# A change to a kernel

A Trainium2 kernel in raw Bass. Each change is traced through the code before it is run; then its result is given, and at the end why.

## The inputs

From the reference program:

~~~python
kernel_name = 'mk_gnn_resnorm_d4_gnn_r16_0c8bf1'
~~~

The reference program's inputs, by name, type and shape:

~~~text
x: float32 [6250, 256]
src: int32 [106250]
dst: int32 [106250]
edge_weight: float32 [106250]
L0_gnn_weight: float32 [256, 256]
L0_gnn_attn_l: float32 [4, 64]
L0_gnn_attn_r: float32 [4, 64]
L1_gnn_W: float32 [256, 256]
L2_gnn_W1: float32 [256, 256]
L2_gnn_b1: float32 [256]
L2_gnn_W2: float32 [256, 256]
L2_gnn_b2: float32 [256]
L3_gnn_W: float32 [256, 256]
~~~

## The kernel

This version passes the check below. Parts that the changes do not touch are left out, as marked.

~~~python
from contextlib import ExitStack
import concourse.bass as bass
from concourse import mybir
F32 = mybir.dt.float32
F32R = mybir.dt.float32r
BF16 = mybir.dt.bfloat16
I32 = mybir.dt.int32
U32 = mybir.dt.uint32
ALU = mybir.AluOpType
ACT = mybir.ActivationFunctionType
AX = mybir.AxisListType
N, D, E = 6250, 256, 106250
P = 128
NBK = 49
LAST = N - (NBK - 1) * P
# ... lines 16 to 42 left out
GROUPS = [0, 7, 14, 21, 28, 35, 42, 46, 49]
NGRP = len(GROUPS) - 1
# ... lines 45 to 50 left out
EARLY_AT = ((7, 14, 18), (20, 32, 34), (33, 39, 44), (34, 44, None), (39, None, None))
AMONG = {28 + 10 * x // 7: x for x in range(14)}
NRAW, SCALE_AT = 5, 38
NSG, PB_ = 13, 7
M0, NMP = 18, 6
MERGED = range(M0, M0 + NMP)
MB0, MB1 = 2 * M0, 2 * (M0 + NMP)
# ... lines 58 to 63 stand in the diff
KEYS_AT = 11
NAW, NR = 4, 3
FILL_C = 1
TW = 4
TG = [range(c, min(c + TW, NC)) for c in range(0, NC, TW)]
HEAD = (0, 1, 2, 5, 6, 3, 4)
HEAD_BLOCKS = [PB_ * i + j for i in HEAD for j in range(PB_)]
HEAD_PARTS = [range(0, 4), range(4, PB_)]
NHEAD = 2 * len(HEAD)
class Lane:
    def __init__(self, e):
        self.e, self.past = e, {}
    def wait_ge(self, sem, value):
        if value > self.past.get(sem, 0):
            self.past[sem] = value
            self.e.wait_ge(sem, value)
def rows_of(b):
    return LAST if b == NBK - 1 else P
def group(g):
    return slice(GROUPS[g], GROUPS[g + 1])
def by_due(steps):
    return sorted(steps, key=lambda x: x[0])
def follow_first(groups, blocks_before):
# ... lines 87 to 94 left out
    groups = list(groups)
# ... lines 96 to 100 left out
    for n, g in enumerate(groups):
        blocks = list(range(GROUPS[g], GROUPS[g + 1]))
# ... lines 103 to 120 left out
    for at_, b in ready:
        k = max(at_, k)
# ... lines 123 to 125 left out
    return by_due(V_), by_due(S_), by_due(T_)
EARLY = len(EARLY_AT)
LATE = range(GROUPS[EARLY], NBK)
BEHIND = [g for g, at_ in enumerate(EARLY_AT) if at_[2] is None]
SHARED = list(range(GROUPS[BEHIND[0]], NBK))[1::2]
def follow_late():
# ... lines 132 to 169 left out
    for _, g in waiting:
        norm(g)
    k = 0
    for at_, b in ready:
        k = max(at_, k)
# ... lines 175 to 180 left out
    return by_due(V_), by_due(S_), by_due(T_)
# ... lines 182 to 184 left out
def first_early():
    out = [[] for _ in range(NBK)]
# ... lines 187 to 197 left out
def first_order():
# ... lines 199 to 208 left out
    for _, (kind, b, *_) in FIRST[EARLY][2]:
# ... lines 210 to 230 left out
PACE = pace()
# ... lines 232 to 247 left out
    done = [(NC * (b + 1), b) for b in range(chunks_of(p) // NC)]
    for i in range(NBK - chunks_of(p) // NC):
        done.append((min(k for k in range(chunks_of(p) + 1) if dense_of(p, k) >= NBK * (i + 1)), NB0[p] + i))
    return sorted(done)
ORDER = {0: list(range(NBK)), **{p: [b for _, b in complete(p)] for p in (1, 2, 3)}}
PLACE = {p: {b: i for i, b in enumerate(order)} for p, order in ORDER.items()}
def follow_pass(p):
    V_, S_, T_ = [], [], []
    for k, b in complete(p):
# ... lines 257 to 265 left out
        elif p == 1:
            for at_, name in ((0, "wsum"), (0, "wmask"), (0, "wdeg"), (0, "sum"), (1, "stat"), (2, "aggr"), (3, "vpe"), (5, "newton0"),
                              (6, "newton1"), (7, "newton2"), (8, "newton3"), (9, "nmr"), (9, "d2")):
                if name != "wsum" or b in D1:
                    V_.append((k + at_, (name, b)))
# ... lines 271 to 322 left out
CHUNKS4 = merged_chunks()
USES4 = [(n_, s_, c) for n_, uses in enumerate(CHUNKS4) for s_, c in uses]
LAST_USE4 = [max(u for u, x in enumerate(USES4) if x[0] == n_) for n_ in range(len(CHUNKS4))]
DENSE4 = [s_ for g in KEPT for s_ in range(4 * g, min(4 * g + 4, NBK))]
def build_steps():
    V_, S_, T_ = [], [], []
    for i, b in enumerate(BORDER):
# ... lines 330 to 342 left out
        for x, j in enumerate(places):
            at_ = int(PACE[i] + x * (PACE[i + 1] - PACE[i]) / len(places))
# ... lines 345 to 416 left out
def general(nc, ctx, a, out, XS, TAB, settled):
# ... lines 418 to 437 left out
    s_gv, s_gp, s_ga, s_gi, s_gd, s_gz, s_gq, s_gs, s_go = (
        ctx.enter_context(nc.semaphore(f"s_g_{n}")) for n in ("v", "p", "a", "i", "d", "z", "q", "s", "o"))
# ... lines 440 to 442 left out
    pe0, n_ = {}, 2
# ... lines 444 to 448 left out
    at = {}
    part = lambda j: GP[j // 2][:, (j % 2) * D:(j % 2 + 1) * D]
    scale = {1: gd[0], 2: gd[1], 3: gd[1], 4: gd[2]}
    def vector(e):
        n = [0]
        def done(ins, name=None):
            ins.then_inc(s_gv, 1)
            n[0] += 1
            if name is not None:
                at[name] = n[0]
# ... lines 459 to 462 left out
        for s_, v in settled():
# ... lines 464 to 480 left out
        def sums(item, key, idx, weighted, take):
            for g, blocks in enumerate(groups):
                step(e.tensor_scalar, gkg[:, :], key[:, :], float(-g * GB * P), None, ALU.add, name=(item, g))
                base, p0 = n[0], pe0[item] + g * (EC + 1) + 1
                with e.Fori(0, EC) as i:
                    e.wait_ge(s_gp, i + p0)
                    e.tensor_copy(gkc[:, :], gkg[:, bass.ds(i, 1)]).then_inc(s_gv, 1)
                    e.tensor_copy(gR[:, 1:2], gw[:, bass.ds(i, 1)]).then_inc(s_gv, 1)
                    e.tensor_copy(gic[:, :], idx[:, bass.ds(i, 1)]).then_inc(s_gv, 1)
# ... lines 490 to 605 left out
    def gpsimd(e):
# ... lines 607 to 610 left out
        for q in (1, 2, 3, 4):
            e.wait_ge(s_gs, 16 * NBK * q)
            e.wait_ge(s_gz, 16 * 4)
            for g in range(len(groups)):
                base = at[("sum", q), g]
                with e.Fori(0, EC) as i:
# ... lines 617 to 619 left out
                    e.indirect_dma_start(gG[:, :], None, TAB[q],
                                         bass.IndirectOffsetOnAxis(ap=gic[:, 0:1], axis=0)).then_inc(s_gg[q], 16)
    def sync(e):
        def dma(dst, src, s_):
            e.dma_start(dst, src).then_inc(s_, 16)
        e.wait_ge(s_gv, at["begin"])
        for t_, n_ in ((gki[0], "dst"), (gki[1], "src"), (gw, "edge_weight")):
# ... lines 627 to 630 left out
        for t_, n_ in zip(gW, ("L1_gnn_W", "L2_gnn_W1", "L2_gnn_W2", "L3_gnn_W")):
            dma(t_[:, :, :], a[n_].rearrange("(t p) d -> p t d", p=P), s_gd)
        for t_, n_ in zip(gb, ("L2_gnn_b1", "L2_gnn_b2")):
# ... lines 634 to 645 left out
def program(nc, a, out):
    dr = lambda n, s, d=F32: nc.dram_tensor(n, s, d, kind="Internal").ap()
    TAB = [None] + [dr(f"T{i}", (N + 1, D)) for i in range(1, 5)]
    XS = dr("XS", (P, NBK * D))
    AT = dr("AT", (NSG, P, NBK * 512), BF16)
    AT0 = dr("AT0", (P, NBK * 512))
    AW = dr("AW", (NDW, P, 2 * NPR * P))
    with ExitStack() as ctx:
        flag = ctx.enter_context(nc.sbuf_tensor("flag", [1, 1], I32))
# ... lines 655 to 663 left out
        X = sb("X", [P, NBK, D])
# ... lines 665 to 681 left out
        br = [sb(f"br{i}", [P, PB_, 512], BF16) for i in range(3)]
# ... lines 683 to 785 left out
        key4, idx4 = sb("key4", [P, NMP, 2, SELF + 1]), sb("idx4", [P, NMP, 2, NCOL + NOWN], U32)
# ... lines 787 to 793 left out
        G4 = sb("G4", [P, NG4, D])
# ... lines 795 to 816 left out
        s_v = sem("s_v")
        at = {}
        s_io, s_tr, s_xt, s_pj, s_ev = sem("s_io"), sem("s_tr"), sem("s_xt"), sem("s_pj"), sem("s_ev")
# ... lines 820 to 825 left out
        s_wg, s_kw, s_wc, s_dn, s_lo, s_hi = (sem(n_) for n_ in ("s_wg", "s_kw", "s_wc", "s_dn", "s_lo", "s_hi"))
        s_ap, s_wp = [sem(f"s_ap{i}") for i in range(4)], [sem(f"s_wp{i}") for i in range(3)]
        s_af = [sem(f"s_af{i}") for i in range(2)]
        s_el, s_e4 = [sem(f"s_el{i}") for i in range(4)], sem("s_e4")
        s_la = [sem(f"s_la{i}") for i in range(NAW)]
        s_t2 = [sem(f"s_t2{i}") for i in range(2)]
        s_t3, s_h3 = [sem(f"s_t3{i}") for i in range(2)], [sem(f"s_h3{i}") for i in range(8)]
        s_dgs, s_sq3, s_bad, s_w4, s_wt = sem("s_dgs"), sem("s_sq3"), sem("s_bad"), sem("s_w4"), sem("s_wt")
        s_cv, s_ca, s_p4, s_ld = sem("s_cv"), sem("s_ca"), sem("s_p4"), [sem(f"s_ld{i}") for i in range(3)]
        s_rk2, s_rw4, s_m4 = sem("s_rk2"), sem("s_rw4"), sem("s_m4")
        s_t4 = [sem(f"s_t4{i}") for i in range(4)]
        s_g4 = [sem(f"s_g4{i}") for i in range(NG4)]
        s_tb1, s_sc = sem("s_tb1"), sem("s_sc")
        s_g = [sem(f"s_g{i}") for i in range(NG)]
        s_xs, s_out = sem("s_xs"), sem("s_out")
# ... lines 841 to 853 left out
        def project_at(p, i):
            return NBK + (p - 1) * NBK + i
        def project_of(p, b):
            return PRODUCT0["table", b] if p == 1 else project_at(p, PLACE[p - 1][b])
# ... lines 858 to 878 left out
        def fills():
            return [(kind, i, m_) for i, b in enumerate(BORDER) for m_ in range(NSG)
# ... lines 881 to 887 left out
        def kept(kind, i, m_):
            if kind == "keepc":
                return s_kc, counted_before(i) * NSG + m_ + 1
            return (s_ar, i * NKEPT + KEPT.index(m_) + 1) if kind == "keep" else (s_kw, weighed_before(i) * NSG + m_ + 1)
# ... lines 892 to 895 left out
        def read_through(w):
# ... lines 897 to 903 left out
            for i in range(3):
                w.wait_ge(s_wp[i], 16 * len(range(i, NSG, 3)))
        def built(w):
# ... lines 907 to 910 left out
            for i in range(3):
                w.wait_ge(s_wp[i], 16 * len(range(i, NDW * NSG, 3)))
# ... lines 913 to 922 left out
        def rows_there(w, p, b):
            if p == 2:
                w.wait_ge(s_h3[b // 7 if b < NBK - 1 else 7], 16)
            else:
                w.wait_ge(s_ev, project_of(3, b) + 1)
        def rows_in(p):
            return H if p == 2 else H4
        def read_before(j):
            return (s_e4, NHEAD - 2 + 2 * j) if j < 2 else (s_p4, j - 1)
# ... lines 932 to 936 left out
        def normalized(p, i):
            if p == 0 and i in SHARED:
                return s_ng, SHARED.index(i) + 1
            if p == 4:
                i = ORDER4.index(i)
            return s_nm, {0: 0, 1: 1, 3: 2, 4: 3}[p] * NBK + i + 1 - sum(b <= i or p > 0 for b in SHARED)
        PIECES = [(g, i) for g in KEPT[1:] for i in range(PB_)]
        wide = lambda g: 512 if g < NSG - 1 else P
        blocks_of = lambda g: range(4 * g, min(4 * g + 4, NBK))
        SIX = [PR, PC, PB[0], PB[1], PA[0], PA[1]]
        bank4 = lambda s_: (PT, PH)[s_ % 2] if MB0 <= s_ < MB1 else SIX[DENSE4.index(s_) % 6]
        PIECE0 = [sum(PB_ * len(blocks_of(g)) for g, _ in PIECES[:j]) for j in range(len(PIECES) + 1)]
        first_piece = lambda g: PIECE0[PIECES.index((g, 0))]
        behind_group = lambda g: PIECE0[PIECES.index((g, PB_ - 1)) + 1]
        pitch = (PIECE0[-1] - 36) / len(USES4)
        use_at = lambda u: 8 + u * pitch
        def closings():
# ... lines 954 to 961 stand in the diff
        CLOSE4 = closings()
        CLOSED4 = {s_: at_ for at_, s_ in CLOSE4}
        FINISH4 = [(at_, g) for at_, g in by_due([(max(CLOSED4[s_] for s_ in blocks_of(g)) + 3, g) for g in range(NSG)])]
        NORMAL4 = by_due([(at_ + 6 + 2 * i, s_) for at_, g in FINISH4 for i, s_ in enumerate(blocks_of(g))])
        ORDER4 = [s_ for _, s_ in NORMAL4]
        def vector(e):
            w = Lane(e)
            n = [0]
            def done(ins, name=None):
                ins.then_inc(s_v, 1)
                n[0] += 1
                if name is not None:
                    at[name] = n[0]
                return n[0]
            def after(*names):
                for name in names:
                    w.wait_ge(s_v, at[name])
# ... lines 979 to 990 left out
            done(e.memset(X[96:128, NBK - 1, :], 0.0), "z_x")
# ... lines 992 to 1005 left out
            done(e.tensor_scalar(off98[:, :], pid[:, :], float(NBK) - 0.5, float(HC * P), ALU.is_ge, ALU.mult), "off98")
# ... lines 1007 to 1013 left out
            done(e.tensor_scalar(thr[:, :], pid[:, :], float(NBK) - 0.5, float(-P * NBK), ALU.is_ge, ALU.mult), "thr0")
            after("thr0")
            done(e.scalar_tensor_tensor(out=thr[:, :], in0=pid[:, :], scalar=float(P), in1=thr[:, :], op0=ALU.mult, op1=ALU.add), "thr")
# ... lines 1017 to 1019 left out
            done(e.tensor_scalar(o98[0:98, :], row98[0:98, :], float(EC), float(E - EC), ALU.mult, ALU.min), "o98")
# ... lines 1021 to 1025 left out
            for t in range(2):
                for col, vec in ((256, atr), (260, atl)):
# ... lines 1028 to 1030 left out
                    done(e.tensor_reduce(W0[:, t, col:col + 4], heads(wtmp[:, :]), AX.X, ALU.add), "wa")
# ... lines 1032 to 1054 left out
            done(e.scalar_tensor_tensor(out=prefix[:, :], in0=turns_, scalar=float(NPOS), in1=apart, op0=ALU.mult, op1=ALU.is_equal), "pr2")
            after("pr2")
            done(e.scalar_tensor_tensor(out=prefix[:, :], in0=apart, scalar=float(TW * NPOS), in1=prefix[:, :], op0=ALU.is_gt, op1=ALU.mult),
                 "prefix")
            done(e.tensor_scalar(apartT, iot[:, 0:TC], pid[:, 0:1], float(TC), ALU.subtract, ALU.add), "pt0")
# ... lines 1060 to 1064 left out
            done(e.scalar_tensor_tensor(out=prefixT[:, :], in0=turnsT, scalar=float(NMP), in1=apartT, op0=ALU.mult, op1=ALU.is_equal), "pt3")
            after("pt3")
            done(e.scalar_tensor_tensor(out=prefixT[:, :], in0=apartT, scalar=float(TC), in1=prefixT[:, :], op0=ALU.is_gt, op1=ALU.mult),
# ... lines 1068 to 1074 left out
            done(e.tensor_scalar(st98[0:98, :], part[0:98, :], o98[0:98, 0:1], float(E - SPAN), ALU.add, ALU.min), "st98")
            after("st98", "off98")
            done(e.tensor_tensor(sti[0:98, :], st98[0:98, :], off98[0:98, :], ALU.add), "sti")
            def soft(g, i):
# ... lines 1079 to 1084 left out
                if i == 0:
                    w.wait_ge(s_ev, PRODUCT0["rows", s7.stop - 1] + 1)
                    done(e.scalar_tensor_tensor(out=A_, in0=B_, scalar=0.01, in1=B_, op0=ALU.mult, op1=ALU.max), ("soft", g, 0))
                elif i == 1:
                    done(e.tensor_reduce(amx[:, s7], A_, AX.X, ALU.max), ("soft", g, 1))
                elif i == 2:
                    done(e.tensor_tensor(B_, A_, bc(amx), ALU.subtract), ("soft", g, 2))
                elif i == 3:
                    w.wait_ge(s_ex, g + 1)
                    done(e.tensor_reduce(asum[:, s7], A_, AX.X, ALU.add), ("soft", g, 3))
# ... lines 1095 to 1110 left out
            def statistics(p, kind, b):
                if kind == "stat":
                    after(("sum", p, b))
                    done(e.bn_stats(st[:, b, :], X[:, b, :]), ("stat", p, b))
# ... lines 1115 to 1117 left out
            def marks(part_):
                t0, owns = ti[:, :, :], slice(MB0, MB1)
                gm = topA[:, :, :]
                if part_ == 0:
# ... lines 1122 to 1124 left out
                    done(e.tensor_scalar(gm, cell[:, :, :], float(M0 - 64) - 0.5, None, ALU.is_ge), "gm0")
                    done(e.tensor_scalar(t0, idx[:, :, :].bitcast(I32), 7, None, ALU.logical_shift_right), "tp0")
                    after("gm0")
                    done(e.scalar_tensor_tensor(out=gm, in0=cell[:, :, :], scalar=float(M0 + NMP - 64) - 0.5, in1=gm, op0=ALU.is_lt, op1=ALU.mult), "gm1")
# ... lines 1129 to 1135 left out
                else:
# ... lines 1137 to 1139 left out
                    done(e.tensor_reduce(edges4[:, :], gm.rearrange("p b c -> p (b c)"), AX.X, ALU.add), "edges4")
                    after("tp2")
                    done(e.scalar_tensor_tensor(out=gm, in0=gm, scalar=float(P - 1), in1=t0, op0=ALU.mult, op1=ALU.mult), "topA")
# ... lines 1143 to 1145 left out
            def first(step):
# ... lines 1147 to 1157 left out
                elif kind == "mix":
# ... lines 1159 to 1161 left out
                    done(e.tensor_reduce(hb[b % 3][:, 0:64], H[:, b, :].rearrange("p (h d) -> p d h", h=4), AX.X, ALU.add), ("mix", b))
                elif kind == "sum":
                    w.wait_ge(l_x[b // 6], 16)
                    after(("mix", b))
                    done(e.tensor_tensor(heads(X[:, b, :]), heads(X[:, b, :]),
# ... lines 1167 to 1169 left out
            def early_group(g, part):
                for _, step in FIRST[g][0][(slice(0, 3), slice(3, -5), slice(-5, None))[part]]:
# ... lines 1172 to 1198 left out
            done(e.tensor_reduce(tot[:, :], vm, AX.X, ALU.add), "tot")
# ... lines 1200 to 1227 left out
            def digit_sums(r):
# ... lines 1229 to 1235 left out
                done(e.tensor_reduce(dsum[0:96, DB * r:DB * (r + 1), :], m6[0:96, :, :].rearrange("p b (a i) -> p b a i", i=6),
                                     AX.X, ALU.add), "dsum")
# ... lines 1238 to 1252 left out
            done(e.tensor_scalar(ok[:, 0:1], PR[:, 0:1], float(E), None, ALU.is_equal), "ok0")
# ... lines 1254 to 1266 left out
            for _, step in FIRST[EARLY][0][:16]:
                first(step)
            early_group(4, 2)
            for _, step in FIRST[EARLY][0][16:]:
# ... lines 1271 to 1285 left out
            def follow(p, step):
# ... lines 1287 to 1294 left out
                if kind == "wsum":
                    sums_there(b)
                    done(e.tensor_reduce(weights, PT[:, D:D + 3], AX.X, ALU.add), ("wsum", b))
# ... lines 1298 to 1326 left out
                elif kind == "sum" and p == 3:
                    after(("rest", 3, b) if b < NB0[3] else ("bias", b))
                    done(e.scalar_tensor_tensor(out=X[:, b, :], in0=hbi, scalar=0.0, in1=X[:, b, :],
                                                op0=ALU.max, op1=ALU.add), ("sum", 3, b))
                elif kind == "sum":
                    w.wait_ge(s_xs, 16 * NGRP)
                    done(e.scalar_tensor_tensor(out=X[:, b, :], in0=sums(p, b), scalar=d1[:, sl], in1=X[:, b, :],
# ... lines 1334 to 1339 left out
                elif kind.startswith("newton"):
                    w.wait_ge(s_sq, NGRP + (0 if p == 1 else NBK) + i + 1)
# ... lines 1342 to 1348 left out
            def onehot(p, k):
# ... lines 1350 to 1357 left out
                if p > 1:
                    slot, _ = gather_of(pass_gather(p, k))
# ... lines 1360 to 1376 left out
            def merge(i):
# ... lines 1378 to 1386 left out
                own4 = lambda t4, h_: t4[:, :, h_, NCOL:NCOL + NOWN].rearrange("p g (b c) -> p g b c", c=2)
# ... lines 1388 to 1402 left out
                elif i == 2:
                    done(e.tensor_tensor(own4(idx4, 0), own6(okey), own6(othere), ALU.mult))
# ... lines 1405 to 1407 left out
                elif x == 1:
                    done(e.scalar_tensor_tensor(out=t_, in0=src_, scalar=float(1 - P * h), in1=mine, op0=ALU.add, op1=ALU.mult))
                    done(e.scalar_tensor_tensor(out=okey, in0=osrc, scalar=float(1 - P * h), in1=omine, op0=ALU.add, op1=ALU.mult))
                elif x == 2:
                    done(e.scalar_tensor_tensor(out=key4[:, :, h, 0:NCOL], in0=t_[:, :, 0:NBK + 1:2], scalar=-1.0, in1=t_[:, :, 1:NBK + 1:2],
                                                op0=ALU.add, op1=ALU.add))
                    done(e.tensor_scalar(own4(key4, h), own6(okey), -1.0, None, ALU.add))
                elif x == 3:
                    done(e.tensor_tensor(t_, row, mine, ALU.mult))
                    done(e.tensor_tensor(both[:, :, 0:NCOL], mine[:, :, 0:NBK + 1:2], mine[:, :, 1:NBK + 1:2], ALU.max))
                elif x == 4:
                    done(e.tensor_tensor(idx4[:, :, h, 0:NCOL], t_[:, :, 0:NBK + 1:2], t_[:, :, 1:NBK + 1:2], ALU.add))
# ... lines 1420 to 1425 stand in the diff
                kind = step[0]
                i = step[1] if len(step) > 1 else 0
                if kind == "low":
                    low(i)
                    return
                if kind == "lanes":
                    w.wait_ge(s_dgs, NDEG)
                    done(e.tensor_copy(iot4[:, :], iot[:, :]), "lanes")
# ... lines 1434 to 1438 left out
                elif kind == "pieces":
                    sets = (wD[:, NBW:NBK, :], slice(0, NDW)), (wD[:, D1[0]:D1[-1] + 1:D1[1] - D1[0], :], slice(NDW, len(PW)))
                    for s_, (w_, at_) in enumerate(sets):
                        done(e.tensor_copy(payw[:, at_, 0, :], w_), ("piece0", s_))
                    for s_, (w_, at_) in enumerate(sets):
                        after(("piece0", s_))
                        done(e.tensor_tensor(wrest[:, at_, :], w_, payw[:, at_, 0, :], ALU.subtract), ("rest0", s_))
                    for s_, (w_, at_) in enumerate(sets):
                        after(("rest0", s_))
                        done(e.tensor_copy(payw[:, at_, 1, :], wrest[:, at_, :]), ("piece1", s_))
                    for s_, (w_, at_) in enumerate(sets):
                        after(("piece1", s_))
                        done(e.tensor_tensor(wrest[:, at_, :], wrest[:, at_, :], payw[:, at_, 1, :], ALU.subtract), ("rest1", s_))
                    for s_, (w_, at_) in enumerate(sets):
                        after(("rest1", s_))
                        done(e.tensor_copy(payw[:, at_, 2, :], wrest[:, at_, :]), "piece2")
# ... lines 1455 to 1484 left out
                elif kind == "pack":
# ... lines 1486 to 1488 left out
                    done(e.tensor_reduce(slot0[:, :], sel[:, :, :], AX.X, ALU.add), ("pack", i))
# ... lines 1490 to 1568 left out
                else:
# ... lines 1570 to 1577 left out
                    done(e.tensor_copy(flag[:, :], ok[0:1, 0:1]), "flag")
            def low(q):
                b = HEAD_BLOCKS[q]
                i = PLACE[3][b]
                w.wait_ge(s_hi, q + 1)
                w.wait_ge(s_t4[i % 4], 16 * (i // 4 + 1))
                e.tensor_tensor(HH[:, 0, b, :], H[:, b, :], HH[:, 1, b, :].bitcast(F32), ALU.subtract).then_inc(s_lo, 1)
# ... lines 1585 to 1604 left out
            at["all"] = n[0]
# ... lines 1606 to 1608 left out
            def cast(j, part_):
                g, i = PIECES[j]
                w.wait_ge(s_ld[j % 3], 16 * (j // 3 + 1))
                w.wait_ge(*read_before(j))
                b0, b1_ = CAST_PARTS[part_]
                ins = e.tensor_copy(cr[(j + 1) % 2][:, b0:b1_, 0:wide(g)], br[j % 3][:, b0:b1_, 0:wide(g)])
                if b1_ == PB_:
                    ins.then_inc(s_cv, 1)
            def close(s):
                ps = bank4(s)
                if s in DENSE4:
                    g = s // 4
                    w.wait_ge(s_e4, NHEAD)
                    w.wait_ge(s_p4, PIECES.index((g, PB_ - 1)) + 1 if g else 0)
                else:
                    w.wait_ge(s_m4, max(u for u, x in enumerate(USES4) if MB0 + x[1] == s) + 1)
                done(e.scalar_tensor_tensor(out=X[:, s, :], in0=ps[:, 0:D], scalar=d3[:, s:s + 1], in1=X[:, s, :],
                                            op0=ALU.mult, op1=ALU.add))
                w.wait_ge(s_v, n[0])
                done(e.scalar_tensor_tensor(out=X[:, s, :], in0=ps[:, D:2 * D], scalar=d3[:, s:s + 1], in1=X[:, s, :],
# ... lines 1629 to 1632 left out
            def finish(f):
                g = FINISH4[f][1]
                s_ = slice(4 * g, min(4 * g + 4, NBK))
                after(*(("aggr", 4, s) for s in blocks_of(g)))
                done(e.tensor_scalar(q2[:, s_, 0], mv[:, s_, 1], EPS, None, ALU.add), ("vpe", 4, g))
            def roots(f):
                g = FINISH4[f][1]
                s_ = slice(4 * g, min(4 * g + 4, NBK))
                w.wait_ge(s_sq, NGRP + 2 * NBK + f + 1)
# ... lines 1642 to 1646 left out
            def hot4(u):
                n_, s_, c = USES4[u]
                w.wait_ge(s_m4, u - NM4 + 1)
                done(e.tensor_scalar(Mr4[u % NM4][:, :], iot4[:, :], key4[:, s_ // 2, s_ % 2, c:c + 1], None, ALU.is_equal), ("M4", u))
            def low4(n_):
                both = R[n_ % NR4]
                w.wait_ge(s_rw4, n_ + 1)
                done(e.tensor_tensor(both[:, D:2 * D], G4[:, n_ % NG4, :], both[:, 0:D].bitcast(F32), ALU.subtract), ("low4", n_))
            def last_pass():
                steps = [(PIECE0[j - 1] + 0.8 + (PIECE0[j] - PIECE0[j - 1]) * 0.21 * part_ if j else -2.0, cast, j, part_) for j in range(0, len(PIECES), 2) for part_ in range(3)]
                steps += [(at_, close, s_) for at_, s_ in CLOSE4]
                steps += [(at_ + 0.2, measure, s_) for at_, s_ in CLOSE4]
                steps += [(at_, finish, f) for f, (at_, _) in enumerate(FINISH4)]
                steps += [(at_ + 2, roots, f) for f, (at_, _) in enumerate(FINISH4)]
                steps += [(use_at(u - NM4) + 1.0, hot4, u) for u in range(len(USES4))]
# ... lines 1662 to 1672 stand in the diff
                e.dma_start(dst, src).then_inc(s_, 16)
            dma(W0[:, :, 0:D], a["L0_gnn_weight"].rearrange("(t p) d -> p t d", p=P), L["w0"])
            dma(atl[:, :], a["L0_gnn_attn_l"].rearrange("(o h) d -> o (h d)", o=1).to_broadcast([P, D]), L["atl"])
            dma(atr[:, :], a["L0_gnn_attn_r"].rearrange("(o h) d -> o (h d)", o=1).to_broadcast([P, D]), L["atr"])
            for t_, n_, s_ in ((W1, "L1_gnn_W", "W1"), (W2, "L2_gnn_W1", "W2"), (W3, "L2_gnn_W2", "W3"), (W4r, "L3_gnn_W", "W4")):
                dma(t_[:, :, :], a[n_].rearrange("(t p) d -> p t d", p=P), L[s_])
            dma(b1[:, :], a["L2_gnn_b1"].rearrange("(o d) -> o d", o=1).to_broadcast([P, D]), L["b1"])
# ... lines 1680 to 1684 left out
            def rows(b):
                w.wait_ge(s_pj, PRODUCT0["rows", b] + 1)
                e.copy(H[:, b, :], PB[b % 2][:, 0:D])
                e.copy(alb[:, b, :], PB[b % 2][:, D:D + 4]).then_inc(s_ev, 1)
            def table(p, b):
                i = PLACE[p - 1][b]
                w.wait_ge(s_pj, project_of(p, b) + 1)
                if p == 1 and b < NRAW:
                    w.wait_ge(s_v, at["mix", b])
                    e.copy(H[:, b, :], projected(p, b)[:, 0:D]).then_inc(s_ev, 1)
# ... lines 1695 to 1711 left out
                e.activation(rows_, projected(p, b)[:, 0:D], ACT.Copy, scale=d_[:, b:b + 1]).then_inc(s_ev, 1)
                if p == 4:
                    w.wait_ge(s_ev, project_at(p, i) + 1)
                    w.wait_ge(s_t4[i % 4], 16 * (i // 4))
                    dma(TAB[4][b * P:b * P + rows_of(b), :], H[0:rows_of(b), b, :], s_t4[i % 4])
            def normalize(p, b, name):
                w.wait_ge(s_v, at["nmr", p, name])
                e.activation(X[:, b, :], X[:, b, :], ACT.Identity, bias=nmr[:, b:b + 1], scale=rstd[:, b, 0:1]).then_inc(s_nm, 1)
            def first(step):
# ... lines 1721 to 1732 left out
                elif kind == "scale":
                    w.wait_ge(s_v, at["d1"])
                    w.wait_ge(s_ev, project_of(1, b) + 1)
# ... lines 1736 to 1772 left out
            def weight_columns(i):
                w.wait_ge(s_v, at["wn", 5])
                w.wait_ge(s_mm, COLUMNS[i][-1] - NG + 1)
                for ks in runs_of(COLUMNS[i]):
                    slot, _ = gather_of(pass_gather(1, ks[0]))
# ... lines 1778 to 1780 left out
            def weighted_rows(p, k):
# ... lines 1782 to 1785 left out
                if m < MOFF[2] + NR:
                    w.wait_ge(s_pj, project_at(2, NBK))
                e.activation(R[m % NR][:, 0:D], G[slot][:, 0:D], ACT.Copy, scale=wD[:, k // NC, k % NC:k % NC + 1]).then_inc(s_rw, 1)
            def high(q):
# ... lines 1790 to 1792 left out
                w.wait_ge(s_ev, project_of(4, b) + 1)
                e.copy(HH[:, 1, b, :], H[:, b, :]).then_inc(s_hi, 1)
            def behind_(step):
# ... lines 1796 to 1840 left out
                elif step[0] == "keep":
                    i, m_ = step[1], step[2]
                    n_ = i * (NKEPT - 1) + KEPT.index(m_) - 1
                    wid = 512 if m_ < NSG - 1 else D
# ... lines 1845 to 1851 left out
                elif step[0] == "keepc":
                    i, m_ = step[1], step[2]
                    wid = 512 if m_ < NSG - 1 else P
# ... lines 1855 to 1857 left out
                elif step[0] == "cast1":
                    m_, n_ = step[2], step[1] * NC1 + step[2]
                    wid = 512 if m_ < NSG - 1 else P
# ... lines 1861 to 1863 left out
                elif step[0] == "keepw":
                    i, m_ = step[1], step[2]
                    n_ = weighed_before(i) * NSG + m_
                    wid = 512 if m_ < NSG - 1 else D
# ... lines 1868 to 1894 left out
            for _, step in FIRST[EARLY][1]:
# ... lines 1896 to 1905 left out
            def cast(j, part_):
                g, i = PIECES[j]
                w.wait_ge(s_ld[j % 3], 16 * (j // 3 + 1))
                w.wait_ge(*read_before(j))
                b0, b1_ = CAST_PARTS[part_]
                ins = e.copy(cr[(j + 1) % 2][:, b0:b1_, 0:wide(g)], br[j % 3][:, b0:b1_, 0:wide(g)])
                if b1_ == PB_:
                    ins.then_inc(s_ca, 1)
# ... lines 1914 to 1920 left out
            def rows4_(n_):
                w.wait_ge(s_g4[n_ % NG4], 16 * (n_ // NG4 + 1))
                w.wait_ge(s_m4, LAST_USE4[n_ - NR4] + 1 if n_ >= NR4 else 0)
                if n_ < NR4:
                    w.wait_ge(s_mm, MOFF[4])
                e.copy(R[n_ % NR4][:, 0:D], G4[:, n_ % NG4, :]).then_inc(s_rw4, 1)
            def last_pass():
                steps = [(PIECE0[j - 1] + 0.8 + (PIECE0[j] - PIECE0[j - 1]) * 0.21 * part_, cast, j, part_) for j in range(1, len(PIECES), 2) for part_ in range(3)]
# ... lines 1929 to 1941 stand in the diff
                w.wait_ge(s_xt, i - 1 if i < turn_at(2, 0) else i)
                if i >= turn_at(2, 0):
                    w.wait_ge(s_w4, 1)
                if i == turn_at(3, 0):
                    w.wait_ge(s_ev, project_at(2, NBK))
                pt = turns(i)
                e.transpose(pt[:, 0:P], src[:, 0:P], ident[:, :])
                e.transpose(pt[:, P:2 * P], src[:, P:2 * P], ident[:, :]).then_inc(s_tr, 1)
            def first_rows(b):
# ... lines 1951 to 1953 left out
                if b >= 2:
                    w.wait_ge(s_ev, PRODUCT0["rows", b - 2] + 1)
# ... lines 1956 to 1960 left out
            def multiply(p, b, Wt):
                w.wait_ge(s_xt, turn_of(p, b) + 1)
                if p == 1 and b >= 2:
                    w.wait_ge(s_ev, project_of(p, b - 2) + 1)
                elif p == 1:
                    w.wait_ge(s_v, at["wn", 5])
                elif p > 1:
                    w.wait_ge(s_ev, project_of(p, b))
# ... lines 1969 to 2000 left out
            def follow(p, step):
                kind, b = step
                if kind == "turn":
                    if p == 2:
                        w.wait_ge(s_hid, PLACE[2][b] + 1)
                    else:
                        w.wait_ge(*normalized(p, PLACE[p][b]))
                    turn(turn_of(p + 1, b), hb[PLACE[2][b] % 3] if p == 2 else X[:, b, :])
# ... lines 2009 to 2038 left out
            def behind_(step):
# ... lines 2040 to 2044 left out
                if kind == "head":
                    head(i)
# ... lines 2047 to 2098 left out
                elif kind == "count":
# ... lines 2100 to 2104 left out
                    if j == 0 and d:
                        w.wait_ge(s_ev, project_of(2, D1[d - 1]) + 1)
# ... lines 2107 to 2149 left out
            def unit(p, u):
# ... lines 2151 to 2154 left out
                if s_ == 0:
# ... lines 2156 to 2159 left out
                    else:
                        w.wait_ge(s_ar, NBK * NKEPT)
                        w.wait_ge(s_kw, NDW * NSG)
                        w.wait_ge(s_kc, len(D1) * NSG)
# ... lines 2164 to 2168 left out
            def head(n):
                i, part = HEAD[n // 2], HEAD_PARTS[n % 2]
                counts, loaded, value = head_place(n)
                if n == 0:
                    w.wait_ge(s_v, max(at["flag"], at["bias", NBK - 1], at["bias", NBK - 2]))
                w.wait_ge(loaded, value)
                w.wait_ge(s_lo, n // 2 * PB_ + part[-1] + 1)
                for bb in part:
                    for s in range(4):
                        ins = e.matmul(SIX[s][:, :], cr[counts][:, bb, s * P:(s + 1) * P], HH[:, :, i * PB_ + bb, :],
                                       start=n == 0 and bb == 0, stop=n == NHEAD - 1 and bb == PB_ - 1)
                ins.then_inc(s_e4, 1)
            def aggregate(p):
                other = behind(p, 2)
                end = chunks_of(p)
                for k in range(end):
# ... lines 2185 to 2194 left out
                    if c == 0 and b >= 2:
                        if p > 1:
                            w.wait_ge(s_v, at["rest", p, b - 2])
                        else:
                            w.wait_ge(s_ev, project_of(2, GB1[b - 2]) + 1)
                    if c == 0 and b < 2 and p == 2:
                        w.wait_ge(s_ev, project_at(2, NBK))
# ... lines 2202 to 2204 left out
                    if c == 0 and p == 1 and b < 2:
                        w.wait_ge(s_ev, project_of(1, NBK - 1) + 1)
# ... lines 2207 to 2220 left out
                for step in due(FOLLOW[p][2], end, end):
                    if p == 3 and step == ("turn", ORDER[3][-1]):
                        for n in range(3, 5):
                            head(n)
                    follow(p, step)
            for _, step in FIRST[EARLY][2]:
# ... lines 2227 to 2238 left out
            for n in range(5, NHEAD - 4):
                head(n)
            def use4(u):
                n_, s_, c = USES4[u]
                first = u == min(x for x, y in enumerate(USES4) if y[1] == s_)
                last_ = u == max(x for x, y in enumerate(USES4) if y[1] == s_)
                w.wait_ge(s_v, max(at["M4", u], at["low4", n_]))
                if first and s_ >= 2:
                    w.wait_ge(s_v, at["sum", 4, MB0 + s_ - 2])
                rows_ = HH[:, :, MB0 + s_, :] if c == SELF else R[n_ % NR4][:, :]
                e.matmul(bank4(MB0 + s_)[:, :], Mr4[u % NM4][:, :], rows_, start=first, stop=last_).then_inc(s_m4, 1)
            def piece(j, uses):
                g, i = PIECES[j]
                w.wait_ge(s_cv if j % 2 == 0 else s_ca, j // 2 + 1)
                d = PIECE0[j]
                for s in blocks_of(g):
                    q = DENSE4.index(s)
                    if i == 0 and q >= 6:
                        w.wait_ge(s_v, at["sum", 4, DENSE4[q - 6]])
                    for bb in range(PB_):
                        b = i * PB_ + bb
                        while uses and use_at(uses[0]) <= d:
                            use4(uses.pop(0))
                        ins = e.matmul(bank4(s)[:, :], cr[(j + 1) % 2][:, bb, (s % 4) * P:(s % 4 + 1) * P], HH[:, :, b, :],
# ... lines 2263 to 2281 stand in the diff
                                                      allow_small_or_imprecise_dtypes=True).then_inc(s_io, 1)
            io(iot[:, :], [[1, P]])
            io(pid[:, :], [[1, 1]], cm=1)
            io(base128[:, :], [[P, NBK]])
            io(irep16[:, :, :], [[1, 16], [0, 6]])
            io(apart, [[1, NC * NPOS]], base=TW * NPOS, cm=-1)
            w.wait_ge(s_v, at["srcN"])
            def rows(i):
                slot, _ = gather_of(i)
                if i >= NG:
                    slot_free(w, i)
                ids = (dstN, srcN)[i % 2]
                e.indirect_dma_start(G[slot][:, 0:D], None, a["x"],
                                     bass.IndirectOffsetOnAxis(ap=ids[:, i // 2:i // 2 + 1], axis=0)).then_inc(s_g[slot], 16)
            for b in range(NBK):
                if b == ROW_AT:
                    w.wait_ge(s_v, at["rowi"])
                    e.indirect_dma_start(keyi[0:98, :], None, a["dst"].rearrange("(n o) -> n o", o=1),
                                         bass.IndirectOffsetOnAxis(ap=rowi[0:98, 0:1], axis=0)).then_inc(L["row"], 16)
                if b == WINDOW_AT:
                    w.wait_ge(s_v, at["sti"])
                    for t_, n_ in ((KD, "dst"), (KS, "src"), (KW, "edge_weight")):
                        e.indirect_dma_start(t_, None, a[n_].rearrange("(n o) -> n o", o=1),
                                             bass.IndirectOffsetOnAxis(ap=sti[0:98, 0:1], axis=0)).then_inc(L["win"], 16)
# ... lines 2306 to 2319 left out
            for b in SHARED:
                w.wait_ge(s_v, at["nmr", 0, GROUPS[GROUP_OF[b]]])
                e.tensor_scalar(X[:, b, :], X[:, b, :], rstd[:, b, 0:1], nmr[:, b:b + 1], ALU.mult, ALU.add).then_inc(s_ng, 1)
            def aggregate(p):
                if p == 1:
                    w.wait_ge(s_tb1, NBK * 16)
                else:
                    stored = s_t2 if p == 2 else s_t3
                    w.wait_ge(stored[0], 16 * ((NBK + 1) // 2))
                    w.wait_ge(stored[1], 16 * (NBK // 2))
                for k in range(chunks_of(p)):
                    slot, _ = gather_of(pass_gather(p, k))
                    slot_free(w, pass_gather(p, k))
                    e.indirect_dma_start(G[slot][:, 0:D], None, TAB[p][0:N, :],
                                         bass.IndirectOffsetOnAxis(ap=idx[:, block_of(p, k), k % NC:k % NC + 1], axis=0)).then_inc(s_g[slot], 16)
                    if p == 2 and k == 8:
                        w.wait_ge(s_v, at["pad"])
# ... lines 2337 to 2354 stand in the diff
                e.dma_start(dst, src).then_inc(s_, 16)
            w.wait_ge(s_v, at["z_nodes"])
            for i, (n_, s_) in enumerate((("dst", "dN"), ("src", "sN"))):
                dma(nodes[0:48, i, :], a[n_][0:48 * P].rearrange("(b p) -> b p", p=P), L[s_])
                dma(nodes[48:49, i, 0:LAST], a[n_][48 * P:N].rearrange("(o p) -> o p", o=1), L[s_ + "t"])
            dma(fst[0:127, :], a["dst"][0:127 * EC].rearrange("(p c) -> p c", c=EC)[:, 0:2], L["dst0"])
            dma(fst[127:128, :], a["dst"][127 * EC:127 * EC + 2].rearrange("(p c) -> p c", p=1), L["dst1"])
            w.wait_ge(s_v, at["z_x"])
            for i in range(8):
                dma(X[:, 6 * i:6 * i + 6, :], a["x"][6 * i * P:(6 * i + 6) * P, :].rearrange("(b p) d -> p b d", p=P), l_x[i])
            dma(X[0:LAST, 48, :], a["x"][48 * P:N, :], l_x[8])
            def store(p, b):
                r, i = rows_of(b), PLACE[p - 1][b]
                w.wait_ge(s_ev, project_of(p, b) + 1)
                if p == 1:
                    w.wait_ge(s_sc, min(b + 1, NRAW))
                    dma(TAB[p][b * P:b * P + r, :], H[0:r, b, :], s_tb1)
                elif p == 2:
                    dma(TAB[p][b * P:b * P + r, :], tst[0:r, i % 2, :], s_t2[i % 2])
                else:
                    dma(TAB[p][b * P:b * P + r, :], H4[0:r, b, :], s_t3[i % 2])
            def keep(kind, i, m_):
                b = BORDER[i]
                wid = 512 if m_ < NSG - 1 else D
                w.wait_ge(*kept(kind, i, m_))
                if kind == "keep":
# ... lines 2381 to 2384 left out
                    dma(AT[m_, :, b * 512:b * 512 + wid], atp[n_ % 4][:, 0:wid], s_ap[n_ % 4])
                else:
                    n_ = weighed_before(i) * NSG + m_
# ... lines 2388 to 2413 left out
            for b in range(NBK):
                store(1, b)
                if b + 1 in GROUPS:
                    g = GROUP_OF[b]
                    dma(XS[:, GROUPS[g] * D:GROUPS[g + 1] * D], X[:, group(g), :].rearrange("p b d -> p (b d)"), s_xs)
            blocks_in = lambda r: range(7 * r, min(7 * r + 7, NBK - 1)) if r < 7 else [NBK - 1]
            def rows_back(r, table):
                if r < 7:
                    n_ = len(blocks_in(r))
                    dma(H[:, 7 * r:7 * r + n_, :], table[7 * r * P:(7 * r + n_) * P, :].rearrange("(b p) d -> p b d", p=P), s_h3[r])
                else:
                    dma(H[0:LAST, NBK - 1, :], table[(NBK - 1) * P:N, :], s_h3[r])
            def reload2(r):
# ... lines 2427 to 2431 left out
                rows_back(r, TAB[2])
# ... lines 2433 to 2435 left out
            for _, (do, *args) in by_due(stores(1) + [(d + 1, (keep, *s_)) for d, s_ in BUILD[1] if s_[0] in ("keep", "keepw")]
                                         + [(BUILD[1][-1][0] + 2 if n_ < NAW - 1 else chunks_of(1), s_) for n_, (_, s_) in enumerate(loads(2)[:NAW])]
                                         + [(reload_at[r], (reload2, r)) for r in range(6)]):
                do(*args)
# ... lines 2440 to 2442 left out
            for _, (do, *args) in by_due(loads(2)[NAW:] + [(6, (sources,)), (10, (second_bias,))] + stores(2) + [(min(d, chunks_of(2) - 1), s_) for d, s_ in at_once]):
                do(*args)
            for _, (do, *args) in loads(3)[7:]:
                do(*args)
            def load_head(n):
                b0, part = HEAD[n // 2] * PB_, HEAD_PARTS[n % 2]
                counts, loaded, _ = head_place(n)
                dma(cr[counts][:, part[0]:part[-1] + 1, :].bitcast(F32),
                    AT0[:, (b0 + part[0]) * 512:(b0 + part[-1] + 1) * 512].rearrange("p (b c) -> p b c", c=512), loaded)
            w.wait_ge(s_dn, DN0[4])
            for n in range(NHEAD - 4):
                if n in (6, 7):
                    w.wait_ge(s_mm, MOFF[4])
# ... lines 2456 to 2484 stand in the diff
        whole.close()
# ... lines 2486 to 2492 stand in the diff
        block.scalar(scalar)
        block.tensor(tensor)
        block.gpsimd(gpsimd)
        block.sync(sync)
def kernel(**inputs):
    import numpy as np
    import concourse.bacc as bacc
# ... lines 2500 to 2506 left out
    out = nc.dram_tensor("out_0", (N, D), F32, kind="ExternalOutput").ap()
# ... lines 2508 to 2510 left out
~~~

## The check

Each version is built for the chip and then run in the instruction-level simulator with its race detector on. The run must end, and the outputs must be finite and agree with the reference within bounds. A version can fail by a data race, a semaphore race, a deadlock, NaN or inf, wrong values, a read of memory that it has not written, or a refusal by the build. The simulator fills memory that was never written with NaN and refuses most reads of bytes that still belong to an earlier tile.

## Change 1, to the kernel above

~~~diff
--- before.py
+++ after.py
@@ -58,6 +58,7 @@
 KEPT = [m_ for m_ in range(NSG) if 2 * m_ not in MERGED]
 NKEPT = len(KEPT)
 NCOL, NOWN = 25, 4
+TAIL4 = 8
 NG4, NM4, NR4 = 7, 3, 3
 SELF = NCOL + NOWN
 CAST_PARTS = [(0, 3), (3, 5), (5, 7)]
@@ -954,8 +955,7 @@
             out = []
             for g in KEPT:
                 at_ = behind_group(g) if g else 0
-                apart_ = 12 if g == NSG - 2 else 28
-                out += [(at_ + 0.7 + (0.05 * i if i < 2 else apart_ * (i - 1)), s_) for i, s_ in enumerate(blocks_of(g))]
+                out += [(at_ + 0.7 + (0.05 * i if i < 2 else 28 * (i - 1)), s_) for i, s_ in enumerate(blocks_of(g))]
             for s_ in range(MB0, MB1):
                 out.append((use_at(max(u for u, x in enumerate(USES4) if MB0 + x[1] == s_)) + 1.2, s_))
             return by_due(out)
@@ -1420,6 +1420,7 @@
                     done(e.tensor_reduce(bad4[:, h:h + 1], both[:, :, 0:NCOL], AX.XY, ALU.add))
                 elif h == 1:
                     done(e.tensor_tensor(bad4[:, 0:1], bad4[:, 0:1], bad4[:, 1:2], ALU.add))
+                    done(e.tensor_scalar(idx4[:, :, :, :], idx4[:, :, :, :], float(N - 1), 0.0, ALU.min, ALU.max))
                     w.wait_ge(s_v, n[0])
                     done(e.tensor_tensor(bad4[:, 2:3], edges4[:, :], bad4[:, 0:1], ALU.subtract), "bad4")
             def behind_(step):
@@ -1662,11 +1663,11 @@
                 steps += [(use_at(LAST_USE4[n_ - NR4] if n_ >= NR4 else n_ - 8) + 2.0, low4, n_) for n_ in range(len(CHUNKS4))]
                 for _, do, *x in by_due(steps):
                     do(*x)
-            after("flag", "lanes")
+            after("lanes")
+            last_pass()
+            after("flag")
             with e.If(e.value_load(flag[0:1, 0:1], min_val=0, max_val=1) < 1):
                 general_vector(e)
-            with e.Else():
-                last_pass()
         def scalar(e):
             w = Lane(e)
             def dma(dst, src, s_):
@@ -1929,13 +1930,20 @@
                 steps += [(at_ + 1, finish, f) for f, (at_, _) in enumerate(FINISH4)]
                 steps += [(at_, normal, s_) for at_, s_ in NORMAL4]
                 steps += [(use_at(LAST_USE4[n_ - NR4] if n_ >= NR4 else n_ - 8) + 1.0, rows4_, n_) for n_ in range(len(CHUNKS4))]
-                for _, do, *x in by_due(steps):
-                    do(*x)
+                return by_due(steps)
+            steps4 = last_pass()
+            for _, do, *x in steps4[:-TAIL4]:
+                do(*x)
             w.wait_ge(s_v, at["flag"])
             with e.If(e.value_load(flag[0:1, 0:1], min_val=0, max_val=1) < 1):
+                w = Lane(e)
+                for _, do, *x in steps4[-TAIL4:]:
+                    do(*x)
                 general_scalar(e)
             with e.Else():
-                last_pass()
+                w = Lane(e)
+                for _, do, *x in steps4[-TAIL4:]:
+                    do(*x)
         def tensor(e):
             w = Lane(e)
             def turn(i, src):
@@ -2263,19 +2271,16 @@
                                        start=b == 0, stop=b == NBK - 1)
                         d += 1
                 ins.then_inc(s_p4, 1)
+            for n in range(NHEAD - 4, NHEAD):
+                head(n)
+            uses = list(range(len(USES4)))
+            for j in range(len(PIECES)):
+                piece(j, uses)
+            for u in uses:
+                use4(u)
             w.wait_ge(s_v, at["flag"])
             with e.If(e.value_load(flag[0:1, 0:1], min_val=0, max_val=1) < 1):
                 general_tensor(e)
-            with e.Else():
-                w.wait_ge(s_v, at["all"])
-                w.wait_ge(s_ev, project_at(4, NBK))
-                for n in range(NHEAD - 4, NHEAD):
-                    head(n)
-                uses = list(range(len(USES4)))
-                for j in range(len(PIECES)):
-                    piece(j, uses)
-                for u in uses:
-                    use4(u)
         def gpsimd(e):
             w = Lane(e)
             io = lambda t_, pat, base=0, cm=0: e.iota(t_, pat, base=base, channel_multiplier=cm,
@@ -2337,18 +2342,17 @@
                         io(irep2[:, :, :], [[1, P], [0, 2]])
             for p in (1, 2, 3):
                 aggregate(p)
+            for i in range(4):
+                w.wait_ge(s_t4[i], 16 * len(range(i, NBK, 4)))
+            for n_, uses in enumerate(CHUNKS4):
+                s_, c = uses[0]
+                if n_ >= NG4:
+                    w.wait_ge(s_v, at["low4", n_ - NG4])
+                e.indirect_dma_start(G4[:, n_ % NG4, :], None, TAB[4][0:N, :],
+                                     bass.IndirectOffsetOnAxis(ap=idx4[:, s_ // 2, s_ % 2, c:c + 1], axis=0)).then_inc(s_g4[n_ % NG4], 16)
             w.wait_ge(s_v, at["flag"])
             with e.If(e.value_load(flag[0:1, 0:1], min_val=0, max_val=1) < 1):
                 general_gpsimd(e)
-            with e.Else():
-                for i in range(4):
-                    w.wait_ge(s_t4[i], 16 * len(range(i, NBK, 4)))
-                for n_, uses in enumerate(CHUNKS4):
-                    s_, c = uses[0]
-                    if n_ >= NG4:
-                        w.wait_ge(s_v, at["low4", n_ - NG4])
-                    e.indirect_dma_start(G4[:, n_ % NG4, :], None, TAB[4][0:N, :],
-                                         bass.IndirectOffsetOnAxis(ap=idx4[:, s_ // 2, s_ % 2, c:c + 1], axis=0)).then_inc(s_g4[n_ % NG4], 16)
         def sync(e):
             w = Lane(e)
             def dma(dst, src, s_):
@@ -2456,29 +2460,35 @@
                 else:
                     w.wait_ge(s_e4, n - 1 if n < 6 else n - 3)
                 load_head(n)
+            for n in range(NHEAD - 4, NHEAD):
+                w.wait_ge(s_e4, n - 3)
+                load_head(n)
+            def load_piece(j):
+                g, i = PIECES[j]
+                b0 = PB_ * i
+                if j >= 3:
+                    w.wait_ge(s_cv if (j - 3) % 2 == 0 else s_ca, (j - 3) // 2 + 1)
+                dma(br[j % 3][:, :, 0:wide(g)],
+                    AT[g, :, b0 * 512:(b0 + PB_) * 512].rearrange("p (b c) -> p b c", c=512)[:, :, 0:wide(g)], s_ld[j % 3])
+            def store_block(s):
+                r = rows_of(s)
+                w.wait_ge(*normalized(4, s))
+                dma(out[s * P:s * P + r, :], X[0:r, s, :], s_out)
+            steps = [(PIECE0[j - 4] + 8.0 if j >= 4 else j - 8.0, load_piece, j) for j in range(len(PIECES))]
+            steps += [(at_ + 24, store_block, s_) for at_, s_ in NORMAL4]
+            steps = by_due(steps)
+            for _, do, x in steps[:-TAIL4]:
+                do(x)
             w.wait_ge(s_v, at["flag"])
             with e.If(e.value_load(flag[0:1, 0:1], min_val=0, max_val=1) < 1):
+                w = Lane(e)
+                for _, do, x in steps[-TAIL4:]:
+                    do(x)
                 general_sync(e)
+                e.wait_ge(s_out, NBK * 16)
             with e.Else():
-                w.wait_ge(s_v, at["all"])
-                w.wait_ge(s_ev, project_at(4, NBK))
-                for n in range(NHEAD - 4, NHEAD):
-                    w.wait_ge(s_e4, n - 3)
-                    load_head(n)
-                def load_piece(j):
-                    g, i = PIECES[j]
-                    b0 = PB_ * i
-                    if j >= 3:
-                        w.wait_ge(s_cv if (j - 3) % 2 == 0 else s_ca, (j - 3) // 2 + 1)
-                    dma(br[j % 3][:, :, 0:wide(g)],
-                        AT[g, :, b0 * 512:(b0 + PB_) * 512].rearrange("p (b c) -> p b c", c=512)[:, :, 0:wide(g)], s_ld[j % 3])
-                def store_block(s):
-                    r = rows_of(s)
-                    w.wait_ge(*normalized(4, s))
-                    dma(out[s * P:s * P + r, :], X[0:r, s, :], s_out)
-                steps = [(PIECE0[j - 4] + 8.0 if j >= 4 else j - 8.0, load_piece, j) for j in range(len(PIECES))]
-                steps += [(at_ + 24, store_block, s_) for at_, s_ in NORMAL4]
-                for _, do, x in by_due(steps):
+                w = Lane(e)
+                for _, do, x in steps[-TAIL4:]:
                     do(x)
                 e.wait_ge(s_out, NBK * 16)
         passes.close()
@@ -2486,7 +2496,8 @@
         def settled():
             return [(s_v, at["all"]), (s_ev, project_at(4, NBK)), (s_nm, 3 * NBK - len(SHARED)), (s_ng, len(SHARED)), (s_mm, MOFF[4]), (s_dn, DN0[4]),
                     (s_xt, turn_at(4, NBK)), (s_tb1, 16 * NBK), (s_t2[0], 16 * ((NBK + 1) // 2)), (s_t2[1], 16 * (NBK // 2)), (s_t3[0], 16 * ((NBK + 1) // 2)),
-                    (s_t3[1], 16 * (NBK // 2)), (s_xs, 16 * NGRP), *((s_t4[i], 16 * len(range(i, NBK, 4))) for i in range(4)), (s_hi, NBK), (s_lo, NBK), (s_e4, NHEAD - 4), *((s_h, 16) for s_h in s_h3)]
+                    (s_t3[1], 16 * (NBK // 2)), (s_xs, 16 * NGRP), *((s_t4[i], 16 * len(range(i, NBK, 4))) for i in range(4)), (s_hi, NBK), (s_lo, NBK), (s_e4, NHEAD), *((s_h, 16) for s_h in s_h3), (s_p4, len(PIECES)),
+                    (s_m4, len(USES4)), (s_rw4, len(CHUNKS4)), (s_cv, (len(PIECES) + 1) // 2), (s_ca, len(PIECES) // 2), (s_out, 16 * NBK)]
         general_vector, general_scalar, general_tensor, general_gpsimd, general_sync = general(nc, ctx, a, out, XS, TAB, settled)
         block = ctx.enter_context(nc.Block())
         block.vector(vector)
~~~

### Trace

1. The hunks in order.
 - Globals: `TAIL4 = 8`.
 - `closings`: the special spacing for `g == NSG - 2` goes.
 - `merge`: one added Vector clamp of all of `idx4` (U32, [P,6,2,29]) in place.
 - Vector tail: `last_pass()` moves out of `Else`, ahead of the flag read.
 - Scalar tail: `last_pass` returns its steps. All but 8 run before the flag wait, and the last 8 are written in both branches.
 - Tensor tail: heads 10..13, pieces and uses move before the flag wait. The waits on `at["all"]` and `s_ev` of `project_at(4, NBK)` go. Banks SIX, PT and PH are touched.
 - Gpsimd tail: the `s_t4` waits and G4 gathers move before the flag wait.
 - Sync tail: loads of `cr` and `br` and stores of `X` move. The same two waits go, and 8 steps are split into the branches.
 - `settled`: `s_e4` becomes NHEAD, and `s_p4, s_m4, s_rw4, s_cv, s_ca, s_out` are added.

2. `closings`. MERGED is 18..23, so KEPT drops m = 9, 10, 11 and is 0..8 and 12. NSG - 2 is 11, which the loop over KEPT never meets. The old `apart_` was always 28, so CLOSE4, FINISH4 and ORDER4 keep every value.

3. The clamp: `e.tensor_scalar(idx4[:, :, :, :], ..., float(N - 1), 0.0, ALU.min, ALU.max)`. The Trainium skill says Vector computes in fp32, exact below 2^24, so a node number up to 6249 survives unchanged. A valid index is not altered, and an absent one is 0. Both operands are SBUF and one input tensor is used, which is legal for Vector.

4. Is the clamp ordered behind the writes of `idx4`? The Trainium skill warns that Vector's pipeline drain does not make a same-engine read-after-write safe without a semaphore. Its neighbour just before, `bad4[:, 0:1]` plus `bad4[:, 1:2]`, reads what the preceding merge step's reduce wrote, so the step needs a wait at its head; that line is among those left out. `idx4` columns 0:25 for h = 1 are written at x == 4, the reduce comes later, and this branch is later still. A wait reaching that reduce covers both column sets. The clamp is followed by `w.wait_ge(s_v, n[0])` before "bad4", so "bad4" starts after the clamp finishes. The only open point is the unprinted entry wait, which the neighbouring line itself requires.

5. Who reads `idx4`, and is it still ordered? Gpsimd formerly waited for `at["flag"]`; now only `s_t4` precedes the gathers. Does full `s_t4` imply flag? `head(0)` on Tensor does `w.wait_ge(s_v, max(at["flag"], ...))`. In `aggregate(3)`, heads 3 and 4 are issued before the last turn, `("turn", ORDER[3][-1])`, and head 0 comes before them. That turn feeds the last projection of pass 4, which feeds `table(4, b)`, whose DMA increments `s_t4`. The four waits sum to 49 tables, so the last one is included. The chain is flag, head 0, last turn, projection, table store, `s_t4`. The flag needs bad4, hence the clamp. Closed for gpsimd, and TAB[4] itself is complete by the same waits.

6. Gather slots: `G4[:, n_ % 7]`. n_ = 0..6 are first uses; n_ = 7 waits `at["low4", 0]`, and low4 follows `s_rw4` ≥ 1, so both readers of slot 0 are done. The last trip has the same form. The old branch held no other waits than those on `s_t4` and `low4`, which are kept, so nothing but the flag wait is lost here.

7. Tensor lost `at["all"]` and `s_ev`. Heads 10..13 accumulate into SIX[0..3], which heads 0..9 already own with `start` only at n == 0. For the new banks, piece 0 has g = KEPT[1] = 1, whose blocks 4..7 have q = 4..7: PA[0], PA[1], then PR and PC. q = 6 waits `("sum", 4, DENSE4[0])`; q = 4 and 5 have no bank wait. Could Scalar still be reading a projection out of PA?

8. `head(13)` waits `s_lo` ≥ 6*7 + 6 + 1 = 49. `low(q)` waits `s_hi` ≥ q + 1, and `high(q)` waits `s_ev` ≥ `project_of(4, b) + 1`. HEAD_BLOCKS covers all 49 blocks, so all table evacuations have finished before head 13. Could Vector still read PA or PT? Piece 0 waits `s_cv` ≥ 1, set by Vector's `cast` in `last_pass`, which stands after `at["all"]` in Vector's order. The Trainium skill describes that queue as strict FIFO. `use4` waits `at["M4", u]`, also numbered after "all", before it writes PT or PH. The lost waits are implied at every bank's first new write.

9. Sync lost the same waits. `load_head(10)` waits `s_e4` ≥ 7 and `load_head(13)` ≥ 10. With parts 0:4 and 4:7 alternating, the region of n = 10 was last read by head 6 if two buffers rotate (`head_place` is left out), and ≥ 7 covers it. These values equal the old ones. The first `br` load comes after `s_e4` ≥ 10. Head 9 on Tensor stands behind `aggregate(3)` and the earlier heads, so earlier Tensor readers of `br` are done. An earlier Vector or Scalar user of `br` is not printed. AT reads follow loads of passes 2 and 3 on this queue.

10. Later piece loads: j = 3 waits `s_cv` ≥ 1 for slot 0; j = 4 waits `s_ca` ≥ 1; the last trips follow the same parity. `cast` 0 waits `s_e4` ≥ 12 before writing `cr[1]`, and cast 1 waits ≥ 14 before `cr[0]`. Unchanged.

11. Scalar and sync splits. `w = Lane(e)` rebinds the function's own `w`, which the closures read, so each branch emits its waits afresh. The increments appear in two branches but one runs, so `s_nm` and `s_out` totals are unchanged. The flag is set before head 0 starts, so the flag wait blocks no cycle: no last-pass step sits upstream of it. Vector's step order is unchanged, and `after("flag")` is long satisfied by then.

12. The If branch with `settled`: counts are NHEAD = 14 heads, one `s_p4` per piece, one `s_m4` per use and 16*49 for `s_out`, all reached since every engine runs the pass in both branches. General stores follow `s_out`, so `out` has no two unordered writers.

13. Weighing: the riskiest new access is Tensor's first write to PA in piece 0 without the old waits; `w.wait_ge(s_lo, n // 2 * PB_ + part[-1] + 1)` and the `s_cv` wait close it. The gathers through `idx4` are closed by the turn behind heads 3 and 4. What remains is an unprinted earlier user of `br`. The forecast is a pass.

Verdict before the run: it passes the check (chance of passing: 82 in 100).

### Result

The version read memory that it had not written, or went out of bounds.

~~~text
RuntimeError: Attempt to read data for sbuf tensor idx4 (id: 177) accessed memory that's potentially conflicting with
  - counts1 (line 662, 
~~~

## Trying a fix

The message, cut after "counts1 (line 662,", says a read of `idx4` (id 177) met bytes still belonging to another tensor, `counts1`, declared at line 662. The change's clamp is a new read of all [P,6,2,29] of `idx4`. Printed writes cover columns 0:NCOL, that is 0:25, for both `h`, but columns 25:29 only through `own4(idx4, 0)`; only `key4` gets `own4(key4, h)` for each `h`. Likely, nothing in the left-out lines writes columns 25:29 at h = 1: a gather takes only `uses[0]`, so a shared own chunk needs one index. The in-place clamp reads these 6 x 4 stale words per partition. A repair must clamp exactly the written columns; filling the gap would only create unused indices. No other printed line reads the whole of `idx4`.

~~~diff
--- before.py
+++ after.py
@@ -1421,5 +1421,6 @@
                 elif h == 1:
                     done(e.tensor_tensor(bad4[:, 0:1], bad4[:, 0:1], bad4[:, 1:2], ALU.add))
-                    done(e.tensor_scalar(idx4[:, :, :, :], idx4[:, :, :, :], float(N - 1), 0.0, ALU.min, ALU.max))
+                    done(e.tensor_scalar(idx4[:, :, 0, :], idx4[:, :, 0, :], float(N - 1), 0.0, ALU.min, ALU.max))
+                    done(e.tensor_scalar(idx4[:, :, 1, 0:NCOL], idx4[:, :, 1, 0:NCOL], float(N - 1), 0.0, ALU.min, ALU.max))
                     w.wait_ge(s_v, n[0])
                     done(e.tensor_tensor(bad4[:, 2:3], edges4[:, :], bad4[:, 0:1], ALU.subtract), "bad4")
~~~

The two clamps cover all 29 columns for h = 0 and the first 25 for h = 1, every column with a printed write, on disjoint bytes. The wait on `n[0]` follows both, and the extra `s_v` increment is counted by `done`, so later names shift together. No space is added. The main risk is a second fault that the early stop hid, such as an unprinted earlier user of `br` once the two waits are gone; a left-out user of the gap is less likely. Chance of passing: 77 in 100.

The patched version passed the check.

The run confirms that the read of half 1 of the last four columns set off the refusal: with it gone the check passes, though the patched version was not run on a chip. The patch cures the fault, keeps the clamp on each printed write, and gives up nothing of the change except one more Vector instruction. That those indices go unused rests on the left-out `merged_chunks`; the pass agrees with it. "A repair must clamp exactly the written columns" was too strict: by the rule of the check, writing the gap before the clamp would also serve.

## Why change 1 failed

The deciding rule stands with the check: the simulator refuses most reads of bytes that still belong to an earlier tile. Before the change, the printed gathers took one column each, through `c:c + 1`.

On a chip the clamp would only turn leftover words into other unused words. The repaired version leaves them unwritten and passes, so no gather appears to use them. That points to the checker alone objecting; the failing version was not run on a chip.

The trace in hindsight. Step 3 fell short. Its "an absent one is 0" can hold only for words that have been written, and it checked only the clamp's arithmetic and operand legality. Step 4 then listed "columns 0:25 for h = 1" as written and went on to ordering, without asking about the rest of that half. "A wait reaching that reduce covers both column sets" speaks of the order of writes, not of whether a write exists. Its claim that "The only open point is the unprinted entry wait" was false: the unwritten columns were open too.

The printed code gave the warning: the full slice in the clamp could have been set against the shape of `idx4` and each printed write.

Step 13 called Tensor's first write to `PA` the riskiest access, counted the gathers as closed, and left only an unprinted earlier user of `br` open. It did not weigh the new clamp; the patched version passed with the uses of `br` unchanged.

To carry over. When a change adds a read of a tensor or widens one, list each earlier write by its exact slice and compare their union with the slice now read. An index tensor may have columns that neither its writers nor its users ever touch.
